# A change to a kernel

A Trainium2 kernel in raw Bass. Each change is traced through the code before it is run; then its result is given, and at the end why.

## The inputs

From the reference program:

~~~python
kernel_name = 'mk_conv_preact_d2_conv_nchw512_6dc32e'
_drawn_inputs = setup_inputs
def setup_inputs(seed: int = 0):
    np.random.seed(seed)
    _w = jnp.asarray
    def _rec_inputs():
        import jax
        import jax.numpy as jnp
        _gk = jax.random.key(seed)
        x = -9.26e-05 + 0.9999 * jax.random.normal(jax.random.fold_in(_gk, 1), (32, 512, 48, 48), jnp.float32)
        return x
    x = _rec_inputs()
    def _L0_conv_setup():
        import jax, jax.numpy as jnp
        import numpy as np
        K = 3
        M = 4
        key = jax.random.key(seed)
        ks = jax.random.split(key, 10)
        N, C, H, W = (32, 512, 48, 48)
        Cm = C // M
        P = 512
        sc = 0.05
        x = jax.random.normal(ks[0], (N, C, H, W), jnp.float32)
        Wc = jax.random.normal(ks[1], (Cm, C), jnp.float32) * sc
        bc = jax.random.normal(ks[2], (Cm,), jnp.float32) * sc
        Wkk = jax.random.normal(ks[3], (K * K,), jnp.float32) * sc
        bkk = jax.random.normal(ks[4], (K * K,), jnp.float32) * sc
        Wck = jax.random.normal(ks[5], (Cm, 2), jnp.float32) * sc
        bck = jax.random.normal(ks[6], (Cm,), jnp.float32) * sc
        b_ad = jax.random.normal(ks[7], (Cm,), jnp.float32) * sc
        Wf = jax.random.normal(ks[8], (P, Cm), jnp.float32) * sc
        bf = jax.random.normal(ks[9], (P,), jnp.float32) * sc
        return {'x': x, 'Wc': Wc, 'bc': bc, 'Wkk': Wkk, 'bkk': bkk, 'Wck': Wck, 'bck': bck, 'b_ad': b_ad, 'Wf': Wf, 'bf': bf}
    _L0_conv_all = _L0_conv_setup()
    _L0_conv_in = {k: v for k, v in _L0_conv_all.items() if k in ('Wc', 'bc', 'Wkk', 'bkk', 'Wck', 'bck', 'b_ad', 'Wf', 'bf', )}
    del _L0_conv_all
    def _L1_conv_setup():
        import jax, jax.numpy as jnp
        import numpy as np
        key = jax.random.key(seed)
        k1, k2 = jax.random.split(key)
        B, Cin, Cout, K, H, W = (32, 16, 16, 3, 256, 256)
        x = jax.random.normal(k1, (1, B * Cin, H, W), dtype=jnp.float32)
        kernels = jax.random.normal(k2, (B * Cout, Cin, K, K), dtype=jnp.float32)
        return {'x': x, 'kernels': kernels, 'batch_size': B}
    _L1_conv_all = _L1_conv_setup()
    _L1_conv_in = {k: v for k, v in _L1_conv_all.items() if k in ('kernels', )}
    del _L1_conv_all
    return {
        "x": x,
        "L0_conv_Wc": _L0_conv_in["Wc"],
        "L0_conv_bc": _L0_conv_in["bc"],
        "L0_conv_Wkk": _L0_conv_in["Wkk"],
        "L0_conv_bkk": _L0_conv_in["bkk"],
        "L0_conv_Wck": _L0_conv_in["Wck"],
        "L0_conv_bck": _L0_conv_in["bck"],
        "L0_conv_b_ad": _L0_conv_in["b_ad"],
        "L0_conv_Wf": _L0_conv_in["Wf"],
        "L0_conv_bf": _L0_conv_in["bf"],
        "L1_conv_kernels": _L1_conv_in["kernels"],
    }
def setup_inputs(seed=0):
    import zlib
    import numpy as np
    out = dict(_drawn_inputs(seed))
    spreads = {}
    factors = {'L0_conv_bc': 8.0,
     'L0_conv_Wkk': 64.0,
     'L0_conv_bkk': 27.782,
     'L0_conv_b_ad': 44.279,
     'L0_conv_bf': 24.515}
    for name, (base, spread) in spreads.items():
        noise = np.random.default_rng([zlib.crc32(name.encode()), seed]).standard_normal(out[name].shape)
        drawn = base * np.exp(spread * noise) if base else spread * noise
        out[name] = jnp.asarray(drawn.astype(out[name].dtype))
    for name, factor in factors.items():
        out[name] = (out[name] * factor).astype(out[name].dtype)
    return out
~~~

## The kernel

This version passes the check below. Parts that the changes do not touch are left out, as marked.

~~~python
from contextlib import ExitStack
import concourse.bass as bass
from concourse import mybir
F32 = mybir.dt.float32
F32R = mybir.dt.float32r
F16 = mybir.dt.float16
ALU = mybir.AluOpType
ACT = mybir.ActivationFunctionType
AX = mybir.AxisListType
P = 128
N, C, H, W = 32, 512, 48, 48
Q = C // P
PX = H * W
CM = 128
TAPS = 9
GC = 16
GQ = P // GC
G = C // GC
OR_ = 6
IR = OR_ + 2
NB = H // OR_
M6 = OR_ * GC
BW = NB * W
# ... lines 24 to 31 left out
XS_RING, HL_RING, U_RING = 5, 4, 2
C_BANKS = 3
X_SLOTS = 7
X1_SLOTS = 1
T_SLOTS = 3
T_SLOT = [0, 1, 2, 0]
UNITS = NT * Q
CUNITS = Q * OR_
PAIRS = G // 2
PER_CHUNK = PAIRS // Q
EARLY = {3: (0, 1), 4: (2, 3)}
# ... lines 43 to 48 stand in the diff
HALF = BAND // 2
# ... lines 50 to 55 stand in the diff
SECOND_ROOT_AT = 0
SPREAD_AFTER = 0
SCALES_BEFORE = 2
MOMENTS_AT = {3: (0, 0), 4: (0, 1)}
MAXIMA_AT = {5: 0}
PREP_MEANS_AT = 6
# ... lines 62 to 68 stand in the diff
X_HIGH_AFTER = {27: (0, 1), 29: (2, 3), 31: (4,)}
DYN_LOW_AT = 13
X_LOW_AT = {13: (0, 1), 14: (2, 3), 15: (4,)}
GATES = 2 * TAPS
def x_slot(c, odd):
    return c if c < 1 else c + 3 * odd
def partition_of(p):
    return GC * {0: 6, 7: 7}.get(p, p - 1)
CONSTS = 10
K_PARTS = 3
T_DMAS = 3
def build(nc, x, wct, bc, kks_in, wrow_in, b_ad, wft, bf, kt, out):
    x_d = x.rearrange("n (q p) h w -> n q p (h w)", q=Q)
    scratch = nc.dram_tensor("x1_rows", (N, Q, OR_, P, ROW), F32, kind="Internal").ap()
    sc_w = scratch.rearrange("n q k p m -> n q p k m")
    sc_m = scratch.rearrange("n q k p m -> n k p q m")
    sc_k = scratch.rearrange("n q k (c j) m -> n q (k c) j m", j=GQ)
    with ExitStack() as ctx:
        def sb(name, shape, dt=F32):
            return ctx.enter_context(nc.sbuf_tensor(name, shape, dt))
        def bank(name):
            return ctx.enter_context(nc.psum_tensor(name, [P, 512], F32))
        def sem(name):
            return ctx.enter_context(nc.semaphore(name))
        big = sb("big", [P, X_SLOTS * PX + T_SLOTS * GQ * BW])
        x1b = sb("x1b", [P, X1_SLOTS, OR_, BW])
        mrow = sb("mrow", [P, Q, W])
        fh = sb("fh", [P, H + 2, W + 2], F32R)
        fl = sb("fl", [P, H + 2, W + 2], F32R)
# ... lines 98 to 101 left out
        un = sb("un", [P, U_RING, NB, W])
        dynh = sb("dynh", [P, TAPS, CM], F32R)
        dynl = sb("dynl", [P, TAPS, CM], F32R)
# ... lines 105 to 110 left out
        gates = sb("gates", [P, CM])
        wrow = sb("dyn_rows", [P, TAPS * CM])
        ind = sb("ind", [P, GC, GQ])
        ones = sb("ones", [P, P])
        bmat = sb("bmat", [P, CM], F32R)
        onesr = sb("onesr", [P, W], F32R)
        ind8 = sb("ind8", [P, GQ])
# ... lines 118 to 123 left out
        bst = sb("bst", [P, Q, 2 * BANDS, 6])
        mv = sb("mv", [P, Q, 2])
        cent = sb("cent", [P, Q, GATES])
        mx = sb("mx", [P, Q, TAPS])
        negm = sb("negm", [P, Q])
        va = sb("va", [P, 6, Q])
        sums = sb("sums", [P, Q, OR_])
# ... lines 131 to 134 left out
        spread = sb("spread", [P, 2, Q, GQ])
        vt = sb("vt", [P, 5, G])
# ... lines 137 to 144 stand in the diff
        pool_const = sem("pool_const")
        group_const = sem("group_const")
# ... lines 147 to 149 left out
        k_lo = sem("k_lo")
        kmax_all = sem("kmax_all")
        kmax_part = sem("kmax_part")
        vec_const = sem("vec_const")
# ... lines 154 to 159 left out
        max_done = sem("max_done")
# ... lines 161 to 165 left out
        dyn_hi = sem("dyn_hi")
# ... lines 167 to 173 left out
        dyn_done = sem("dyn_done")
# ... lines 175 to 185 left out
        c_mm = sem("c_mm")
        x1_done = sem("x1_done")
        cen_done = sem("cen_done")
        sq_done = sem("sq_done")
# ... lines 190 to 194 left out
        out_done = sem("out_done")
        x_in = [sem(f"x_in{c}") for c in range(Q)]
        x1_out = [sem(f"x1_out{c}") for c in range(Q)]
        t_in = [sem(f"t_in{c}") for c in range(Q)]
# ... lines 199 to 205 stand in the diff
        xb = big[:, 0:X_SLOTS * PX].rearrange("p (s m) -> p s m", m=PX)
        tb = big[:, X_SLOTS * PX:].rearrange("p (a j b w) -> p a j b w", a=T_SLOTS, j=GQ, w=W)
        stage_flat = big[:, X_SLOTS * PX + T_SLOTS * GQ * BW - G * M6 * 3:]
        stage = stage_flat.rearrange("p (g m) -> p g m", m=M6)
        kh_flat = k_h[:, :, :, :].rearrange("p g t m -> p (g t m)")
        kl_flat = k_l[:, :, :, :].rearrange("p g t m -> p (g t m)")
        kt_once = un[:, :, :, :].rearrange("p a b w -> p (a b w)")[:, 0:kt.shape[0] * kt.shape[1] * kt.shape[2] // P]
        kt_flat = kt.rearrange("c g m -> (c g m)").rearrange("(p m) -> p m", p=P)
        def kernel_part(i):
# ... lines 215 to 222 stand in the diff
        def y_rows(half, k):
            return xs[:, half, 0:PX].rearrange("p (b k w) -> p k b w", k=OR_, w=W)[:, k]
        def pair_banks(p):
            return pb if p % 2 else pd
        def reached(eng, semaphore, value):
            if not isinstance(value, int) or value > 0:
                eng.wait_ge(semaphore, value)
        def images(eng, step):
            step(0, 0, d=False)
            step(1, 1)
            with nc.Fori(2, N - 2, 2, engines=[eng.engine], hint_back_edge=True) as n:
                step(n, 0)
                step(n + 1, 1)
            step(N - 2, 0)
            step(N - 1, 1, more=False)
        block = ctx.enter_context(nc.Block())
# ... lines 239 to 251 stand in the diff
                sp.dma_start(behind, mrow[:, :, :]).then_inc(behind_out, 16)
                sp.dma_start(ahead, mrow[:, :, :]).then_inc(ahead_out, 16)
# ... lines 254 to 260 stand in the diff
                sp.wait_ge(x1_out[c], written)
# ... lines 262 to 268 stand in the diff
                sp.dma_start(dst[0:M6], whole).then_inc(t_in[c], 16)
                sp.dma_start(dst[above:above + GC], over).then_inc(t_in[c], 16)
                sp.dma_start(dst[below:below + GC], under).then_inc(t_in[c], 16)
# ... lines 272 to 278 stand in the diff
                if not isinstance(n, int) or n >= 2:
                    store(n - 2, Q - 1)
                if more:
# ... lines 282 to 288 stand in the diff
                        load_t(n - 1, c)
# ... lines 290 to 305 stand in the diff
            for dst, src in ((wc[:, :, :], wct), (wf_once, wft), (wrow[0:GATES + 1, :], wrow_in), (kks[0:GATES, :], kks_in),
                             (gates[32:33, :], bc.rearrange("(a p) -> a p", a=1)),
# ... lines 308 to 310 left out
                sp.dma_start(dst, src).then_inc(const_in, 16)
            sp.wait_ge(bands_zero, 1)
            for p in range(IR):
                lo, hi = max(0, p - 2), min(OR_ - 1, p)
                k, at = partition_of(p), 2 - p + lo
                sp.dma_start(stage[k:k + GC, :, lo * GC:(hi + 1) * GC],
# ... lines 317 to 331 stand in the diff
            for c in range(1, Q):
                pool.memset(token[:, c:c + 1], 0.0).then_inc(stored[c], 16)
            pool.memset(ind[:, :, :], 1.0).then_inc(pool_const, 1)
            for n, sign in enumerate((1, -1)):
                pool.wait_ge(pool_const, n + 1)
                pool.affine_select(out=ind[:, :, :], in_=ind[:, :, :], compare_op=ALU.is_ge, fill=0.0, base=0,
                                   pattern=[[-sign * GQ, GC], [-sign, GQ]], channel_multiplier=sign).then_inc(pool_const, 1)
            pool.wait_ge(kmax_part, 1)
            pool.partition_all_reduce(kout[:, 1:2], kout[:, 0:1], P, bass.bass_isa.ReduceOp.max).then_inc(kmax_all, 1)
            for i in range(K_PARTS):
                pool.wait_ge(k_hi, i + 1)
                scaled, high, low = kernel_part(i)
                pool.tensor_tensor(low, scaled, high, ALU.subtract).then_inc(k_lo, 1)
            def d_groups(n, groups):
                for g in groups:
                    pool.wait_ge(hl_hi, n * G + g + 1)
                    pool.tensor_tensor(hl[:, g % HL_RING, 1, :, 1:W + 1], un[:, g % U_RING], hl[:, g % HL_RING, 0, :, 1:W + 1],
                                       ALU.subtract).then_inc(hl_lo, 1)
            def step(n, odd, d=True, more=True):
# ... lines 351 to 353 left out
            d_groups(N - 1, range(G))
        @block.scalar
        def _(act):
            def d_groups(n, groups):
                for g in groups:
                    if g % GQ == 0:
                        act.wait_ge(t_in[g // GQ], (n + 1) * 16 * T_DMAS)
# ... lines 361 to 367 stand in the diff
                    act.activation(hl[:, g % HL_RING, 0, :, 1:W + 1], un[:, g % U_RING], ACT.Copy).then_inc(hl_hi, 1)
            def x_high(n, odd, i):
# ... lines 370 to 376 left out
                act.activation(xs_at(0, i, nr * W), xb[:, x_slot(c, odd), r0 * W:(r0 + nr) * W], ACT.Identity,
                               bias=negm[:, c:c + 1]).then_inc(xs_hi, 1)
            def f_high(n, t):
                r0, nr = TILES[t]
                act.wait_ge(a_mm, n * UNITS + Q * (t + 1))
                act.activation(fh[:, r0 + 1:r0 + 1 + nr, 1:W + 1], pac[:, t % 2, 0:nr * W].rearrange("p (r w) -> p r w", w=W),
                               ACT.Relu).then_inc(f_hi, 1)
            def y_high(n, t):
                nr = TILES[t][1]
                act.wait_ge(b_mm, n * NT + t + 1)
                act.activation(xs_at(0, t, nr * W), pb[:, t % 2, 0:nr * W], ACT.Identity, bias=badc[:, 0:1]).then_inc(y_hi, 1)
            def square(n, c):
                act.wait_ge(x1_done, n * CUNITS + (c + 1) * OR_)
                if c == 0:
                    reached(act, var_done, n)
# ... lines 392 to 398 stand in the diff
                act.activation(va[:, 3, :], ps[:, 8:8 + Q], ACT.Sqrt, bias=eps[:, 0:1]).then_inc(sd_done, 1)
            def root_second(n):
# ... lines 401 to 403 left out
            def gate_rows(n):
                act.wait_ge(stat_mm, 3 * n + 3)
                act.activation(gates[0:GATES, :], ps[0:GATES, 128:128 + CM], ACT.Relu).then_inc(gates_relu, 1)
                act.wait_ge(gates_relu, n + 1)
                act.activation(gates[0:GATES, :], gates[0:GATES, :], ACT.Identity, bias=kks[0:GATES, 1:2],
# ... lines 409 to 419 stand in the diff
                act.activation(high, scaled, ACT.Copy).then_inc(k_hi, 1)
            def step(n, odd, d=True, more=True):
                for t in range(NT):
                    for i in range(t * Q, (t + 1) * Q):
                        if i >= AHEAD:
# ... lines 425 to 431 stand in the diff
                    y_high(n, t)
                    if t == SECOND_ROOT_AT and d:
                        root_second(n - 1)
                    if not d and t < K_PARTS:
                        kernels(t)
# ... lines 437 to 444 stand in the diff
                        gate_rows(n + 1)
                    if g == DYN_HIGH_AFTER and more:
# ... lines 447 to 460 stand in the diff
        @block.vector
        def _(vec):
            def chain(semaphore, n, per_image):
                count = [0]
                def go(ins):
                    count[0] += 1
                    assert count[0] <= per_image
                    ins.then_inc(semaphore, 1)
# ... lines 469 to 471 left out
            def memsets():
                vec.memset(f32(fh[:, :, :]), 0.0)
                vec.memset(f32(fl[:, :, :]), 0.0)
# ... lines 475 to 477 left out
                vec.memset(gates[:, :], 1.0)
                vec.memset(f32(bmat[:, :]), 0.0)
                vec.memset(eps[:, 0:1], EPS)
                vec.memset(eps[:, 1:2], EPS / XSCALE ** 2).then_inc(vec_const, 1)
            def groups():
                vec.wait_ge(pool_const, 3)
                vec.tensor_reduce(ind8[:, :], ind[:, :, :].rearrange("p c j -> p j c"), AX.X, ALU.add).then_inc(group_const, 1)
                vec.wait_ge(group_const, 1)
                vec.tensor_scalar(ind[:, :, :], ind8[:, :].unsqueeze(1).to_broadcast([P, GC, GQ]), 1.0 / GC, None,
                                  ALU.mult).then_inc(group_const, 1)
            def kernel_maximum():
                vec.wait_ge(const_in, CONSTS * 16)
                vec.tensor_reduce(kout[:, 0:1], kt_once, AX.X, ALU.max, apply_absolute_value=True).then_inc(kmax_part, 1)
            def constants():
                vec.wait_ge(vec_const, 1)
                vec.tensor_copy(bmat[0:1, :], bc_rows[0:1, 0, :])
                vec.tensor_copy(bmat[32:33, :], bc_rows[32:33, 0, :])
                go_const(vec.tensor_copy(wfh[:, :], wf_once))
# ... lines 496 to 501 stand in the diff
                vec.tensor_scalar(kout[:, 2:3], kout[:, 3:4], 1.0 / XSCALE, None, ALU.mult).then_inc(vec_const, 1)
            def inverse_root(out_, sd, half_v, go):
# ... lines 504 to 506 left out
                return vec.scalar_tensor_tensor(out=out_, in0=sd, scalar=1.5, in1=out_, op0=ALU.add, op1=ALU.mult)
            def moments(n, odd, c, parts=range(2 * BANDS)):
                vec.wait_ge(x_in[c], (n + 1) * 16)
                for i in parts:
                    ins = vec.bn_stats(bst[:, c, i, :], xb[:, x_slot(c, odd), i * HALF:(i + 1) * HALF])
                if parts[-1] == 2 * BANDS - 1:
                    ins.then_inc(bn_done, 1)
            def maxima(n, odd, c):
                for band in range(BANDS):
                    src = xb[:, x_slot(c, odd), band * BAND:(band + 1) * BAND]
                    ins = vec.tensor_reduce(mx[:, c, 3 * band:3 * band + 3], src.rearrange("p (r l w) -> p l r w", r=CELL, l=3),
                                            AX.XY, ALU.max)
# ... lines 519 to 527 stand in the diff
            def prep_variances(n):
                vec.wait_ge(stat_mm, 3 * n + 1)
                vec.tensor_scalar(negm[:, :], ps[:, 0:Q], -1.0, None, ALU.mult).then_inc(negm_done, 1)
                vec.wait_ge(negm_done, n + 1)
                vec.tensor_tensor(va[:, 0, :], mv[:, :, 0], negm[:, :], ALU.add).then_inc(dve_prep, 1)
                vec.wait_ge(dve_prep, PREP_LINKS * n + 1)
# ... lines 534 to 540 stand in the diff
                    at = [2]
                    def go(ins):
                        at[0] += 1
                        ins.then_inc(dve_prep, 1)
                        vec.wait_ge(dve_prep, PREP_LINKS * n + at[0])
                    vec.wait_ge(sd_done, n + 1)
                    go(vec.tensor_scalar(va[:, 4, :], ps[:, 8:8 + Q], EPS, -0.5, ALU.add, ALU.mult))
                    inverse_root(va[:, 5, :], va[:, 3, :], va[:, 4, :], go).then_inc(dve_prep, 1)
                    assert at[0] == 6
                elif step == 1:
                    vec.wait_ge(dve_prep, PREP_LINKS * n + 7)
                    vec.tensor_tensor(wcs[:, :, :], wc[:, :, :], va[:, 5, :].unsqueeze(2).to_broadcast([P, Q, CM]),
                                      ALU.mult).then_inc(stat_ready, 1)
                else:
                    vec.wait_ge(stat_ready, 3 * (n + 1))
                    vec.tensor_copy(wch[:, :, :], wcs[:, :, :]).then_inc(dve_prep, 1)
                    vec.wait_ge(dve_prep, PREP_LINKS * (n + 1))
# ... lines 558 to 564 stand in the diff
                vec.wait_ge(x1_done, (n + 1) * CUNITS)
                vec.tensor_reduce(vb[:, 0, :], sums[:, :, :], AX.X, ALU.add).then_inc(dve_stat, 1)
                vec.wait_ge(dve_stat, STAT_LINKS * n + 1)
                vec.tensor_scalar(nmean[:, :], vb[:, 0, :], -1.0 / PX, None, ALU.mult).then_inc(nmean_done, 1)
            def x1_group_means(n):
                vec.wait_ge(stat_mm2, 2 * n + 1)
                reached(vec, behind_out, n * 16)
                reached(vec, ahead_out, n * 16)
                vec.tensor_scalar(mrow[:, :, :], ps[:, 32:32 + Q].unsqueeze(2).to_broadcast([P, Q, W]), -1.0, None,
                                  ALU.mult).then_inc(mrow_done, 1)
                vec.tensor_tensor(vb[:, 1, :], ps[:, 32:32 + Q], nmean[:, :], ALU.subtract).then_inc(dve_stat, 1)
                vec.wait_ge(dve_stat, STAT_LINKS * n + 2)
                vec.tensor_tensor(vb[:, 2, :], vb[:, 1, :], vb[:, 1, :], ALU.mult).then_inc(dve_stat, 1)
                vec.wait_ge(cen_done, (n + 1) * Q)
                vec.tensor_tensor(vb[:, 3, :], cen[:, :], nmean[:, :], ALU.subtract).then_inc(dve_stat, 1)
                vec.wait_ge(dve_stat, STAT_LINKS * n + 4)
                vec.tensor_tensor(vb[:, 3, :], vb[:, 3, :], vb[:, 3, :], ALU.mult).then_inc(dve_stat, 1)
                vec.wait_ge(dve_stat, STAT_LINKS * n + 5)
                vec.tensor_tensor(vb[:, 2, :], vb[:, 2, :], vb[:, 3, :], ALU.subtract).then_inc(dve_stat, 1)
            def x1_variances(n):
                vec.wait_ge(sq_done, (n + 1) * Q)
                vec.wait_ge(dve_stat, STAT_LINKS * n + 6)
                vec.scalar_tensor_tensor(out=vb[:, 0, :], in0=m2[:, :], scalar=1.0 / PX, in1=vb[:, 2, :],
                                         op0=ALU.mult, op1=ALU.add).then_inc(var_done, 1)
                vec.wait_ge(var_done, n + 1)
                mask = ind8[:, :].unsqueeze(1).to_broadcast([P, Q, GQ])
                vec.tensor_tensor(spread[:, 0], nmean[:, :].unsqueeze(2).to_broadcast([P, Q, GQ]), mask, ALU.mult)
                vec.tensor_tensor(spread[:, 1], vb[:, 0, :].unsqueeze(2).to_broadcast([P, Q, GQ]), mask,
                                  ALU.mult).then_inc(stat_ready2, 1)
            SCALE_STEPS = 6
            def x1_scales(n, step):
                if step:
                    vec.wait_ge(dve_stat, STAT_LINKS * n + 6 + step)
                if step == 0:
                    vec.wait_ge(sd2_done, n + 1)
                    vec.tensor_scalar(vt[:, 1, :], ps[:, 96:96 + G], -0.5 * XSCALE ** -2, -0.5 * EPS * XSCALE ** -2, ALU.mult,
                                      ALU.add).then_inc(dve_stat, 1)
# ... lines 602 to 613 left out
            def x_low(n, odd, i):
# ... lines 615 to 617 left out
                vec.scalar_tensor_tensor(out=xs_at(1, i, nr * W), in0=xb[:, x_slot(c, odd), r0 * W:(r0 + nr) * W],
                                         scalar=negm[:, c:c + 1], in1=f32(xs_at(0, i, nr * W)),
                                         op0=ALU.add, op1=ALU.subtract).then_inc(xs_lo, 1)
            def f_low(n, t):
                r0, nr = TILES[t]
                vec.wait_ge(f_hi, n * NT + t + 1)
                if t == 0:
                    reached(vec, sq_done, n * Q)
                vec.scalar_tensor_tensor(out=fl[:, r0 + 1:r0 + 1 + nr, 1:W + 1],
                                         in0=pac[:, t % 2, 0:nr * W].rearrange("p (r w) -> p r w", w=W), scalar=0.0,
                                         in1=f32(fh[:, r0 + 1:r0 + 1 + nr, 1:W + 1]), op0=ALU.max,
                                         op1=ALU.subtract).then_inc(f_lo, 1)
            def y_low(n, t):
                nr = TILES[t][1]
                vec.wait_ge(y_hi, n * NT + t + 1)
                vec.scalar_tensor_tensor(out=xs_at(1, t, nr * W), in0=pb[:, t % 2, 0:nr * W], scalar=badc[:, 0:1],
                                         in1=f32(xs_at(0, t, nr * W)), op0=ALU.add, op1=ALU.subtract).then_inc(y_lo, 1)
            def residual(n, odd, u):
                c, k = divmod(u, OR_)
# ... lines 637 to 655 stand in the diff
                for t in range(NT):
                    for i in range(t * Q, (t + 1) * Q):
                        if i >= AHEAD:
                            x_low(n, odd, i)
# ... lines 660 to 665 stand in the diff
                y_low(n, 0)
                for t in range(1, NT):
# ... lines 668 to 670 left out
                    if more and t <= len(STATS_IN_B):
                        moments(n + 1, 1 - odd, STATS_IN_B[t - 1])
                        maxima(n + 1, 1 - odd, STATS_IN_B[t - 1])
                    y_low(n, t)
# ... lines 675 to 683 stand in the diff
                    if more and r in MAXIMA_AT:
                        maxima(n + 1, 1 - odd, MAXIMA_AT[r])
                    if more:
                        if r == PREP_MEANS_AT:
# ... lines 688 to 694 stand in the diff
                            prep_scaled(n + 1, 0)
                            prep_scaled(n + 1, 1)
                        if r == PREP_SCALED_AT + 1:
# ... lines 698 to 700 left out
                        if r == DYN_LOW_AT:
                            dyn_low(n + 1)
            memsets()
# ... lines 704 to 722 stand in the diff
                output(N - 1, p)
        @block.tensor
        def _(pe):
# ... lines 726 to 729 left out
            def a_tile(n, t):
# ... lines 731 to 733 left out
                acc = pac[:, t % 2, 0:nr * W]
                pe.matmul(acc.rearrange("p (r w) -> p r w", w=W), bmat[:, :], onesr[:, :].unsqueeze(1).to_broadcast([P, nr, W]),
# ... lines 736 to 741 left out
            def b_tile(n, t):
# ... lines 743 to 746 left out
                acc = pb[:, t % 2, 0:nr * W].rearrange("p (r w) -> p r w", w=W)
                for k in range(TAPS):
                    dy, dx = divmod(k, 3)
                    ins = three(acc, dynh[:, k, :], dynl[:, k, :], fh[:, r0 + dy:r0 + dy + nr, dx:dx + W],
                                fl[:, r0 + dy:r0 + dy + nr, dx:dx + W], k == 0, k == TAPS - 1)
                ins.then_inc(b_mm, 1)
            def c_unit(n, u):
# ... lines 754 to 756 left out
                if u >= C_BANKS:
                    pe.wait_ge(x1_done, n * CUNITS + u - C_BANKS + 1)
                three(pac[:, u % C_BANKS, 0:BW].rearrange("p (b w) -> p b w", w=W), wfh[:, c * P:(c + 1) * P], wfl[:, c * P:(c + 1) * P],
                      y_rows(0, k), y_rows(1, k), True, True).then_inc(c_mm, 1)
            def d_pair(n, p):
                reached(pe, out_done, n * PAIRS + p - 1)
                for g in (2 * p, 2 * p + 1):
                    pe.wait_ge(hl_lo, n * G + g + 1)
                    acc = pair_banks(p)[0:M6, g % 2, 0:BW].rearrange("p (b w) -> p b w", w=W)
                    s = g % HL_RING
                    for dx in range(3):
                        ins = three(acc, k_h[:, g, dx, :], k_l[:, g, dx, :], hl[:, s, 0, :, dx:dx + W], hl[:, s, 1, :, dx:dx + W],
                                    dx == 0, dx == 2)
                    ins.then_inc(d_mm, 1)
# ... lines 771 to 773 left out
            def group_variance(n):
                pe.wait_ge(stat_ready, 3 * n + 2)
                pe.matmul(ps[:, 8:8 + Q], ind_m, va[:, 2, :], start=True, stop=True).then_inc(stat_mm, 1)
            def kernel_inputs(n):
                pe.wait_ge(stat_ready, 3 * n + 3)
                pe.wait_ge(cent_done, n + 1)
                acc = ps[0:GATES, 128:128 + CM]
                for c in range(Q):
                    pe.matmul(acc, cent[:, c, :], wcs[:, c, :], start=c == 0, stop=False)
                pe.matmul(acc, f32(onesr[32:33, 0:GATES]), gates[32:33, :], start=False, stop=True).then_inc(stat_mm, 1)
# ... lines 784 to 790 stand in the diff
                pe.wait_ge(nmean_done, n + 1)
                pe.matmul(ps[:, 32:32 + Q], ind_m, nmean[:, :], start=True, stop=True).then_inc(stat_mm2, 1)
            def x1_spread(n):
                pe.wait_ge(stat_ready2, n + 1)
                pe.matmul(ps[:, 64:64 + 2 * G], ones[:, :], spread[:, :, :, :].rearrange("p a q j -> p (a q j)"),
# ... lines 796 to 804 stand in the diff
                    b_tile(n, t)
                    if t == SPREAD_AFTER and d:
# ... lines 807 to 820 stand in the diff
                        if r == GROUP_VARIANCE_AFTER:
                            group_variance(n + 1)
                        if r == KERNEL_INPUTS_AFTER:
                            kernel_inputs(n + 1)
                        if r == KERNELS_AFTER:
                            pe.wait_ge(x1_done, (n + 1) * CUNITS)
                            dyn_kernels(n + 1)
            ind_m = ind[:, :, :].rearrange("p c j -> p (c j)")
            pe.wait_ge(group_const, 2)
# ... lines 830 to 839 stand in the diff
def kernel(x, L0_conv_Wc, L0_conv_bc, L0_conv_Wkk, L0_conv_bkk, L0_conv_Wck, L0_conv_bck, L0_conv_b_ad, L0_conv_Wf,
# ... lines 841 to 844 left out
    kks = np.zeros((GATES, 2), np.float32)
    kks[0:TAPS, 0] = 1.0
    kks[TAPS:, 0] = np.asarray(L0_conv_Wkk)
    kks[TAPS:, 1] = np.asarray(L0_conv_bkk)
    wck = np.asarray(L0_conv_Wck)
    wrow = np.zeros((GATES + 1, TAPS, CM), np.float32)
    for k in range(TAPS):
        wrow[k, k] = wck[:, 1]
        wrow[TAPS + k, k] = wck[:, 0]
    wrow[GATES] = np.asarray(L0_conv_bck)
    laid_out = {
        "x": np.asarray(x).reshape(N, Q, GQ, GC, H, W).transpose(0, 1, 3, 2, 4, 5).reshape(N, C, H, W),
        "wct": np.asarray(L0_conv_Wc).reshape(CM, Q, GQ, GC).transpose(3, 2, 1, 0).reshape(P, Q, CM),
        "bc": np.asarray(L0_conv_bc),
        "kks": kks,
        "wrow": wrow.reshape(GATES + 1, TAPS * CM),
        "b_ad": np.asarray(L0_conv_b_ad),
        "wft": np.asarray(L0_conv_Wf).T.reshape(CM, Q, GQ, GC).transpose(0, 1, 3, 2).reshape(CM, C),
        "bf": np.asarray(L0_conv_bf).reshape(Q, GQ, GC).transpose(2, 1, 0).reshape(P, Q),
# ... lines 864 to 876 left out
~~~

## The check

Each version is built for the chip and then run in the instruction-level simulator with its race detector on. The run must end, and the outputs must be finite and agree with the reference within bounds. A version can fail by a data race, a semaphore race, a deadlock, NaN or inf, wrong values, a read of memory that it has not written, or a refusal by the build. The simulator fills memory that was never written with NaN and refuses most reads of bytes that still belong to an earlier tile.

## Change 1, to the kernel above

~~~diff
--- before.py
+++ after.py
@@ -43,6 +43,7 @@
 EARLY_GROUPS = 4
 AHEAD = XS_RING
 C_AT = {0: 0, 4: 1, 8: 2, 11: 3}
+C_AT_LAST = {0: 0, 2: 1, 4: 2, 6: 3}
 CELL = 16
 BANDS = H // CELL
 BAND = CELL * W
@@ -50,6 +51,11 @@
 STATS_IN_B = (1, 2, 3)
 STATS_LATE = (0,)
 SQUARE_AFTER = {6: 0, 14: 1, 22: 2}
+SQUARE_AFTER_LAST = {5: 0, 9: 1, 13: 2, 17: 3}
+SUMS_LAST = 7
+MEANS_LAST = 8
+GROUP_STATS_LAST = 10
+SPREAD_LAST = 12
 ROOT_AFTER = 23
 GATES_AFTER = 27
 DYN_HIGH_AFTER = 29
@@ -62,7 +68,7 @@
 GROUP_MEAN_AFTER = 7
 PREP_VARIANCES_AT = 8
 GROUP_VARIANCE_AFTER = 9
-PREP_SCALED_AT = 10
+PREP_SCALED_AT = 9
 KERNEL_INPUTS_AFTER = 11
 KERNELS_AFTER = 12
 X1_SUMS_AT = 12
@@ -137,8 +143,8 @@
         s_t = sb("s_t", [P, G])
         b_t = sb("b_t", [P, G])
         pac = ctx.enter_context(nc.psum_tensor("pac", [P, C_BANKS, 512], F32))
-        pb = ctx.enter_context(nc.psum_tensor("pb", [P, 2, 512], F32))
-        pd = ctx.enter_context(nc.psum_tensor("pd", [P, 2, 512], F32))
+        pbd = ctx.enter_context(nc.psum_tensor("pbd", [P, 4, 512], F32))
+        pb, pd = pbd[:, 0:2, :], pbd[:, 2:4, :]
         ps = bank("ps")
         const_in = sem("const_in")
         kt_in = sem("kt_in")
@@ -199,7 +205,8 @@
         stored = [sem(f"stored{c}") for c in range(Q)]
         def f32(ap):
             return ap.bitcast(F32)
-        dyn_acc = pac[:, :, 0:3 * CM]
+        def dyn_acc(n):
+            return pbd[:, 1:4, 0:3 * CM] if isinstance(n, int) and n == 0 else pac[:, :, 0:3 * CM]
         dynh_banks = dynh[:, :, :].rearrange("p (a k) m -> p a (k m)", a=C_BANKS)
         bc_rows = x1b[:, 0, 0, 0:2 * CM].rearrange("p (a m) -> p a m", a=2)
         wf_once = wcs[:, :, :].rearrange("p a b -> p (a b)")
@@ -215,8 +222,22 @@
             m = GQ * BW
             b = (2, 0, 1)[i]
             return stage_flat[:, b * m:(b + 1) * m], kh_flat[:, b * m:(b + 1) * m], kl_flat[:, b * m:(b + 1) * m]
-        def t_slot(c):
+        x_flat = big[:, 0:X_SLOTS * PX]
+        def is_step(n, k):
+            return isinstance(n, int) and n == k
+        def t_slot(n, c):
+            if is_step(n, N - 1):
+                if c < 2:
+                    at = 4 * PX + c * GQ * BW
+                    return x_flat[:, at:at + GQ * BW].rearrange("p (j b w) -> p j b w", j=GQ, w=W)
+                return tb[:, c - 1, :, :, :]
             return tb[:, T_SLOT[c], :, :, :]
+        def x1_home(n, c):
+            if is_step(n, 0) and c:
+                return tb[:, c - 1].rearrange("p j b w -> p (j b w)")[:, 0:OR_ * BW].rearrange("p (k m) -> p k m", k=OR_)
+            if is_step(n, N - 1) and c:
+                return xb[:, x_slot(c, 0), :].rearrange("p (k m) -> p k m", k=OR_)
+            return x1b[:, 0]
         def xs_at(half, i, m):
             lo = i % XS_RING * MAXW
             return xs[:, half, lo:lo + m]
@@ -239,13 +260,13 @@
         @block.sync
         def _(sp):
             def load_x(n, odd, c):
-                if isinstance(n, int) and n == 1 and c in STATS_IN_B:
+                if is_step(n, 1) and c in STATS_IN_B:
                     sp.wait_ge(max_done, Q)
                 sp.dma_start(xb[:, x_slot(c, odd), :], x_d[n, c]).then_inc(x_in[c], 16)
             def write_x1(n, c):
                 dst, made = sc_w[n, c, :, :, AT:AT + BW], n * CUNITS + (c + 1) * OR_
                 sp.wait_ge(x1_done, made)
-                sp.dma_start(dst, x1b[:, c % X1_SLOTS]).then_inc(x1_out[c], 16)
+                sp.dma_start(dst, x1_home(n, c)).then_inc(x1_out[c], 16)
             def write_means(n):
                 behind, ahead = sc_m[n, 0, :, :, AT + BW:AT + BW + W], sc_m[n, OR_ - 1, :, :, AT - W:AT]
                 sp.wait_ge(mrow_done, n + 1)
@@ -254,7 +275,7 @@
             def load_t(n, c):
                 written = (n + 1) * 16
                 above, below = partition_of(0), partition_of(IR - 1)
-                dst = t_slot(c).rearrange("p j b w -> p j (b w)")
+                dst = t_slot(n, c).rearrange("p j b w -> p j (b w)")
                 whole = sc_k[n, c, :, :, AT:AT + BW]
                 over = sc_k[n, c, M6 - GC:M6, :, AT - W:AT - W + BW]
                 under = sc_k[n, c, 0:GC, :, AT + W:AT + W + BW]
@@ -262,7 +283,13 @@
                 if c == 0:
                     sp.wait_ge(behind_out, written)
                     sp.wait_ge(ahead_out, written)
-                if T_SLOT[c] in T_SLOT[:c]:
+                if is_step(n, 0) and c < Q - 1:
+                    sp.wait_ge(x1_out[c + 1], 16)
+                    sp.wait_ge(sq_done, Q)
+                if is_step(n, N - 1):
+                    if c >= 2:
+                        sp.wait_ge(stored[c - 1], written)
+                elif T_SLOT[c] in T_SLOT[:c]:
                     sp.wait_ge(stored[T_SLOT.index(T_SLOT[c])], written)
                 else:
                     sp.wait_ge(stored[Q - 1 if c == 0 else c], written)
@@ -272,7 +299,12 @@
             def store(n, c):
                 dst, made = out[n, c], n * PAIRS + (c + 1) * PER_CHUNK
                 sp.wait_ge(out_done, made)
-                sp.dma_start(dst, t_slot(c)[0:M6].rearrange("p j b w -> p (j b w)")).then_inc(stored[c], 16)
+                sp.dma_start(dst, t_slot(n, c)[0:M6].rearrange("p j b w -> p (j b w)")).then_inc(stored[c], 16)
+            def store_pair(n, p):
+                at = 2 * p % GQ
+                sp.wait_ge(out_done, n * PAIRS + p + 1)
+                sp.dma_start(out[n, p // PER_CHUNK, :, at * BW:(at + 2) * BW],
+                             t_slot(n, p // PER_CHUNK)[0:M6, at:at + 2].rearrange("p j b w -> p (j b w)")).then_inc(stored[p // PER_CHUNK], 16)
             def step(n, odd, d=True, more=True):
                 if more:
                     load_x(n + 1, 1 - odd, 1)
@@ -282,7 +314,7 @@
                     load_x(n + 1, 1 - odd, 2)
                     load_x(n + 1, 1 - odd, 3)
                 if d:
-                    if isinstance(n, int) and n == 1:
+                    if is_step(n, 1):
                         sp.wait_ge(k_lo, K_PARTS)
                     write_means(n - 1)
                     for c in range(Q - 1):
@@ -290,16 +322,29 @@
                 write_x1(n, 0)
                 if more:
                     load_x(n + 1, 1 - odd, 0)
-                if d:
+                    if d:
+                        store(n - 1, 0)
+                    write_x1(n, 1)
+                    if d:
+                        load_t(n - 1, Q - 1)
+                        store(n - 1, 1)
+                    write_x1(n, 2)
+                    if d:
+                        store(n - 1, 2)
+                    write_x1(n, 3)
+                else:
+                    write_x1(n, 1)
                     store(n - 1, 0)
-                write_x1(n, 1)
-                if d:
+                    write_x1(n, 2)
                     load_t(n - 1, Q - 1)
+                    write_x1(n, 3)
                     store(n - 1, 1)
-                write_x1(n, 2)
-                if d:
+                    write_means(n)
+                    load_t(n, 0)
+                    load_t(n, 1)
+                    load_t(n, 2)
                     store(n - 1, 2)
-                write_x1(n, 3)
+                    load_t(n, 3)
             for c in range(Q):
                 sp.dma_start(xb[:, x_slot(c, 0), :], x_d[0, c]).then_inc(x_in[c], 16)
             sp.wait_ge(vec_const, 1)
@@ -317,15 +362,12 @@
                              kt[:, :, at * GC:(at + hi - lo + 1) * GC]).then_inc(kt_in, 16)
             images(sp, step)
             store(N - 2, Q - 1)
-            write_means(N - 1)
             for c in range(Q - 1):
-                load_t(N - 1, c)
-            store(N - 1, 0)
-            load_t(N - 1, Q - 1)
-            for c in range(1, Q):
                 store(N - 1, c)
+            for p in range(PAIRS - PER_CHUNK, PAIRS):
+                store_pair(N - 1, p)
             for c in range(Q):
-                sp.wait_ge(stored[c], (N + 1 if c else N) * 16)
+                sp.wait_ge(stored[c], (N, N + 1, N + 1, N + PER_CHUNK)[c] * 16)
         @block.gpsimd
         def _(pool):
             pool.memset(stage, 0.0).then_inc(bands_zero, 1)
@@ -361,7 +403,7 @@
                     if g == 0:
                         act.wait_ge(st_done, n + 1)
                     reached(act, hl_lo, n * G + g - U_RING + 1)
-                    act.activation(un[:, g % U_RING], t_slot(g // GQ)[:, g % GQ], ACT.Identity,
+                    act.activation(un[:, g % U_RING], t_slot(n, g // GQ)[:, g % GQ], ACT.Identity,
                                    bias=b_t[:, g:g + 1], scale=s_t[:, g:g + 1]).then_inc(u_done, 1)
                     act.wait_ge(u_done, n * G + g + 1)
                     reached(act, d_mm, n * G + g - HL_RING + 1)
@@ -392,7 +434,7 @@
                 act.activation(cen[:, c:c + 1], sums[:, c, 0:1], ACT.Copy, scale=-1.0 / BW).then_inc(cen_done, 1)
                 act.wait_ge(cen_done, n * Q + c + 1)
                 reached(act, sq_done, n * Q + c)
-                act.activation(fl[:, 1:H + 1, 1:W + 1], x1b[:, c % X1_SLOTS].rearrange("p k (b w) -> p (k b) w", w=W), ACT.Square,
+                act.activation(fl[:, 1:H + 1, 1:W + 1], x1_home(n, c).rearrange("p k (b w) -> p (k b) w", w=W), ACT.Square,
                                bias=cen[:, c:c + 1], accum_out=m2[:, c:c + 1]).then_inc(sq_done, 1)
             def root_first(n):
                 act.wait_ge(stat_mm, 3 * n + 2)
@@ -409,11 +451,11 @@
                                scale=kks[0:GATES, 0:1]).then_inc(gates_done, 1)
             def dyn_high(n):
                 act.wait_ge(dyn_mm, n + 1)
-                act.activation(dynh_banks, dyn_acc, ACT.Relu).then_inc(dyn_hi, 1)
+                act.activation(dynh_banks, dyn_acc(n), ACT.Relu).then_inc(dyn_hi, 1)
             def kernels(i):
                 if i == 0:
                     act.wait_ge(kt_in, IR * 16)
-                    act.wait_ge(vec_const, 2)
+                    act.wait_ge(vec_const, 3)
                 scaled, high, _ = kernel_part(i)
                 act.activation(scaled, scaled, ACT.Copy, scale=kout[:, 0:1]).then_inc(k_scaled, 1)
                 act.wait_ge(k_scaled, i + 1)
@@ -425,7 +467,12 @@
                             x_high(n, odd, i)
                     if t:
                         f_high(n, t - 1)
+                    if is_step(n, 0) and t == 2:
+                        act.wait_ge(const_in, CONSTS * 16)
+                        gate_rows(0)
                 f_high(n, NT - 1)
+                if is_step(n, 0):
+                    dyn_high(0)
                 for t in range(NT):
                     if t in EARLY and d:
                         d_groups(n - 1, EARLY[t])
@@ -437,8 +484,9 @@
                 for g in range(EARLY_GROUPS, G):
                     if d:
                         d_groups(n - 1, [g])
-                    if g in SQUARE_AFTER:
-                        square(n, SQUARE_AFTER[g])
+                    squares = SQUARE_AFTER if more else SQUARE_AFTER_LAST
+                    if g in squares:
+                        square(n, squares[g])
                     if g == ROOT_AFTER and more:
                         root_first(n + 1)
                     if g == GATES_AFTER and more:
@@ -447,14 +495,12 @@
                         dyn_high(n + 1)
                     for i in X_HIGH_AFTER.get(g, ()) if more else ():
                         x_high(n + 1, 1 - odd, i)
-                square(n, Q - 1)
+                if more:
+                    square(n, Q - 1)
             act.wait_ge(vec_const, 1)
             root_first(0)
-            act.wait_ge(const_in, CONSTS * 16)
-            gate_rows(0)
             for i in range(AHEAD):
                 x_high(0, 0, i)
-            dyn_high(0)
             images(act, step)
             root_second(N - 1)
             d_groups(N - 1, range(G))
@@ -496,6 +542,8 @@
                 vec.tensor_tensor(wfl[:, :], wf_once, f32(wfh[:, :]), ALU.subtract)
                 go_const(vec.tensor_tensor(bc_rows[32:33, 1, :], bc_rows[32:33, 0, :], f32(bmat[32:33, :]), ALU.subtract))
                 go_const(vec.tensor_copy(bmat[32:33, :], bc_rows[32:33, 1, :]))
+                vec.sem_inc(vec_const, 1)
+            def kernel_scales():
                 vec.wait_ge(kmax_all, 1)
                 go_const(vec.tensor_scalar(kout[:, 3:4], kout[:, 1:2], 1e-30, 1.0 / WSCALE, ALU.max, ALU.mult))
                 go_const(vec.reciprocal(kout[:, 0:1], kout[:, 3:4]))
@@ -519,9 +567,8 @@
                 ins.then_inc(max_done, 1)
             PREP_LINKS = 8
             def prep_means(n):
-                vec.wait_ge(max_done, Q * (n + 1))
                 vec.wait_ge(bn_done, Q * (n + 1))
-                vec.tensor_copy(cent[:, :, 0:TAPS], mx[:, :, :])
+                vec.tensor_copy(va[:, 4, 0:1], bst[:, 0, 0, 0:1])
                 for c in range(Q):
                     ins = vec.bn_aggr(mv[:, c, :], bst[:, c].rearrange("p t s -> p (t s)"))
                 ins.then_inc(stat_ready, 1)
@@ -534,7 +581,9 @@
                 vec.tensor_tensor(va[:, 1, :], va[:, 0, :], va[:, 0, :], ALU.mult).then_inc(dve_prep, 1)
                 vec.wait_ge(dve_prep, PREP_LINKS * n + 2)
                 vec.tensor_tensor(va[:, 2, :], va[:, 1, :], mv[:, :, 1], ALU.add).then_inc(stat_ready, 1)
-                vec.tensor_tensor(cent[:, :, 0:TAPS], cent[:, :, 0:TAPS], negm[:, :].unsqueeze(2).to_broadcast([P, Q, TAPS]), ALU.add)
+            def centred(n):
+                vec.wait_ge(max_done, Q * (n + 1))
+                vec.tensor_tensor(cent[:, :, 0:TAPS], mx[:, :, :], negm[:, :].unsqueeze(2).to_broadcast([P, Q, TAPS]), ALU.add)
                 vec.tensor_copy(cent[:, :, TAPS:GATES], va[:, 0, :].unsqueeze(2).to_broadcast([P, Q, TAPS])).then_inc(cent_done, 1)
             def prep_scaled(n, step):
                 if step == 0:
@@ -558,7 +607,7 @@
                     vec.tensor_tensor(wcl[:, :, :], wcs[:, :, :], f32(wch[:, :, :]), ALU.subtract).then_inc(wc_done, 1)
             def dyn_low(n):
                 vec.wait_ge(dyn_hi, n + 1)
-                vec.scalar_tensor_tensor(out=dynl[:, :, :].rearrange("p (a k) m -> p a (k m)", a=C_BANKS), in0=dyn_acc, scalar=0.0, in1=f32(dynh_banks),
+                vec.scalar_tensor_tensor(out=dynl[:, :, :].rearrange("p (a k) m -> p a (k m)", a=C_BANKS), in0=dyn_acc(n), scalar=0.0, in1=f32(dynh_banks),
                                          op0=ALU.max, op1=ALU.subtract).then_inc(dyn_done, 1)
             STAT_LINKS = 11
             def x1_means(n):
@@ -637,19 +686,24 @@
                 if k == 0:
                     if c == 0:
                         reached(vec, x1_out[Q - 1], n * 16)
-                    else:
+                        if is_step(n, 1):
+                            for before in range(Q - 1):
+                                vec.wait_ge(x1_out[before], 16)
+                    elif is_step(n, 0):
+                        vec.wait_ge(k_lo, K_PARTS)
+                    elif not is_step(n, N - 1):
                         vec.wait_ge(x1_out[c - 1], (n + 1) * 16)
                     reached(vec, sq_done, n * Q + c)
                 vec.wait_ge(c_mm, n * CUNITS + u + 1)
                 vec.scalar_tensor_tensor(
-                    out=x1b[:, c % X1_SLOTS, k, :].rearrange("p (b w) -> p b w", w=W),
+                    out=x1_home(n, c)[:, k, :].rearrange("p (b w) -> p b w", w=W),
                     in0=pac[:, u % C_BANKS, 0:BW].rearrange("p (b w) -> p b w", w=W), scalar=bfc[:, c:c + 1],
                     in1=xb[:, x_slot(c, odd), :].rearrange("p (b k w) -> p k b w", k=OR_, w=W)[:, k],
                     op0=ALU.add, op1=ALU.add, accum_out=sums[:, c, k:k + 1]).then_inc(x1_done, 1)
             def output(n, p):
                 vec.wait_ge(d_mm, n * G + 2 * (p + 1))
                 at = 2 * p % GQ
-                dst = t_slot(p // PER_CHUNK)[0:M6, at:at + 2].rearrange("p j b w -> p j (b w)")
+                dst = t_slot(n, p // PER_CHUNK)[0:M6, at:at + 2].rearrange("p j b w -> p j (b w)")
                 vec.scalar_tensor_tensor(out=dst, in0=pair_banks(p)[0:M6, :, 0:BW], scalar=kout[0:M6, 2:3], in1=dst,
                                          op0=ALU.mult, op1=ALU.add).then_inc(out_done, 1)
             def step(n, odd, d=True, more=True):
@@ -660,6 +714,10 @@
                     if t:
                         f_low(n, t - 1)
                 f_low(n, NT - 1)
+                if is_step(n, 0):
+                    dyn_low(0)
+                    kernel_maximum()
+                    kernel_scales()
                 if d:
                     x1_group_means(n - 1)
                     x1_variances(n - 1)
@@ -675,9 +733,16 @@
                 for r in range(PAIRS):
                     if d:
                         output(n - 1, r)
-                    if r in C_AT:
-                        for u in range(C_AT[r] * OR_, (C_AT[r] + 1) * OR_):
+                    chunks = C_AT if more else C_AT_LAST
+                    if r in chunks:
+                        for u in range(chunks[r] * OR_, (chunks[r] + 1) * OR_):
                             residual(n, odd, u)
+                    if not more:
+                        if r == SUMS_LAST:
+                            x1_means(n)
+                        if r == GROUP_STATS_LAST:
+                            x1_group_means(n)
+                            x1_variances(n)
                     if more and r in MOMENTS_AT:
                         c, part = MOMENTS_AT[r]
                         moments(n + 1, 1 - odd, c, range(part * BANDS, (part + 1) * BANDS))
@@ -688,7 +753,8 @@
                             prep_means(n + 1)
                         if r == PREP_VARIANCES_AT:
                             prep_variances(n + 1)
-                    if r == X1_SUMS_AT:
+                            centred(n + 1)
+                    if more and r == X1_SUMS_AT:
                         x1_means(n)
                     if more:
                         if r == PREP_SCALED_AT:
@@ -704,19 +770,19 @@
             groups()
             for c in range(Q):
                 moments(0, 0, c)
-                maxima(0, 0, c)
+                if c < Q - 1:
+                    maxima(0, 0, c)
             prep_means(0)
-            kernel_maximum()
             prep_variances(0)
+            vec.wait_ge(const_in, CONSTS * 16)
             constants()
             for i in range(3):
                 prep_scaled(0, i)
             for i in range(AHEAD):
                 x_low(0, 0, i)
-            dyn_low(0)
+            maxima(0, 0, Q - 1)
+            centred(0)
             images(vec, step)
-            x1_group_means(N - 1)
-            x1_variances(N - 1)
             for i in range(SCALE_STEPS):
                 x1_scales(N - 1, i)
             for p in range(PAIRS):
@@ -784,7 +850,7 @@
             def dyn_kernels(n):
                 pe.wait_ge(gates_done, n + 1)
                 for i in range(C_BANKS):
-                    ins = pe.matmul(dyn_acc[:, i, :], gates[0:GATES + 1, :], wrow[0:GATES + 1, i * 3 * CM:(i + 1) * 3 * CM],
+                    ins = pe.matmul(dyn_acc(n)[:, i, :], gates[0:GATES + 1, :], wrow[0:GATES + 1, i * 3 * CM:(i + 1) * 3 * CM],
                                     start=True, stop=True)
                 ins.then_inc(dyn_mm, 1)
             def x1_group_means(n):
@@ -796,9 +862,16 @@
                           start=True, stop=True).then_inc(stat_mm2, 1)
             def step(n, odd, d=True, more=True):
                 pe.wait_ge(wc_done, n + 1)
-                pe.wait_ge(dyn_done, n + 1)
+                if not is_step(n, 0):
+                    pe.wait_ge(dyn_done, n + 1)
                 for t in range(NT):
                     a_tile(n, t)
+                    if is_step(n, 0) and t == 1:
+                        kernel_inputs(0)
+                    if is_step(n, 0) and t == 3:
+                        dyn_kernels(0)
+                if is_step(n, 0):
+                    pe.wait_ge(dyn_done, 1)
                 if d:
                     reached(pe, out_done, (n - 1) * PAIRS)
                 for t in range(NT):
@@ -807,14 +880,17 @@
                         x1_spread(n - 1)
                 for r in range(PAIRS):
                     if d:
-                        if isinstance(n, int) and n == 1 and r == 0:
+                        if is_step(n, 1) and r == 0:
                             pe.wait_ge(k_lo, K_PARTS)
                         d_pair(n - 1, r)
-                    if r in C_AT:
-                        for u in range(C_AT[r] * OR_, (C_AT[r] + 1) * OR_):
+                    chunks = C_AT if more else C_AT_LAST
+                    if r in chunks:
+                        for u in range(chunks[r] * OR_, (chunks[r] + 1) * OR_):
                             c_unit(n, u)
-                    if r == PAIRS - 1:
+                    if r == (PAIRS - 1 if more else MEANS_LAST):
                         x1_group_means(n)
+                    if not more and r == SPREAD_LAST:
+                        x1_spread(n)
                     if more:
                         if r == GROUP_MEAN_AFTER:
                             group_mean(n + 1)
@@ -830,10 +906,7 @@
             group_mean(0)
             group_variance(0)
             pe.wait_ge(vec_const, 2)
-            kernel_inputs(0)
-            dyn_kernels(0)
             images(pe, step)
-            x1_spread(N - 1)
             for p in range(PAIRS):
                 d_pair(N - 1, p)
 INPUTS = ["x", "wct", "bc", "kks", "wrow", "b_ad", "wft", "bf", "kt"]
~~~

### Trace

1. Hunks in order.
- Constants: `C_AT_LAST`, `SQUARE_AFTER_LAST` and four last-image positions are added; `PREP_SCALED_AT` goes from 10 to 9.
- PSUM: `pb`, `pd` become views of `pbd` (4 banks).
- `dyn_acc(n)`: image 0 uses `pbd` banks 1..3, others `pac`.
- `t_slot(n, c)`, `x1_home(n, c)`: new homes in images 0 and 31.
- SP: `load_t` waits, `store_pair`, a last-step order, final counts on `stored`.
- ACT: `vec_const` 3, `gate_rows(0)` and `dyn_high(0)` moved into image 0, last squares.
- DVE: `kernel_scales` and `centred` split off, new `residual` waits, last statistics moved into step 31.
- PE: `kernel_inputs(0)`, `dyn_kernels(0)` inside the A tiles, `x1_spread` at r=12 of step 31.

2. PSUM space and operands. `pac` 3, `pbd` 4, `ps` 1: eight banks. `dyn_acc(0)` is [128, 3, 384], as the `pac` form was, one bank per matmul. Does anything else use `pbd` then? Image 0 has `d=False`, so no `d_pair`; `b_tile(0,1)` uses bank 1, but `pe.wait_ge(dyn_done, 1)` stands before the B loop, and `dyn_low` reads after `dyn_hi`. ACT, DVE and PE are therefore serial on those banks.

3. Image 0 startup: is there a cycle? PE runs `a_tile(0,0)`, `a_tile(0,1)` (units 0..7), then `kernel_inputs(0)`, needing `stat_ready` 3 and `cent_done` 1. DVE gives both before `images`: `prep_scaled(0,1)`, then `centred(0)` after five `x_low`. ACT at t=2 issues units 8..11 (ring of 5, so `a_mm` up to 7), `f_high(0,1)`, then `gate_rows(0)`, which needs `stat_mm` 3. PE's t=3 `dyn_kernels(0)` needs `gates_done` 1. ACT reaches `dyn_high(0)` after its last `f_high`; DVE reaches `dyn_low(0)` after its last `f_low`. The chain runs forward only.

4. Constants. Does a consumer lose its `const_in` wait? DVE now waits before `constants()`; earlier `prep_means(0)` and `prep_variances(0)` use no constants. ACT waits inside t=2, before `kks`; `root_first` needs only `eps`. PE's `gates[32:33]` follows `vec_const` 2, and `wrow` follows `gates_done`.

5. `vec.sem_inc(vec_const, 1)` is a sequencer increment, which the Trainium skill's PSUM page warns is no completion signal by itself. What precedes it is `go_const(vec.tensor_copy(bmat[32:33...]))`. The tail of `chain` is left out; the dependent pairs, such as `bc_rows[32:33, 1, :]` written and then read by the next `go_const`, need `go` to wait after each instruction. With that the last copy, and the in-order ones before it, are finished. Counts: memsets 1, `sem_inc` 2, `kernel_scales` 3; PE waits 2, `kernels(0)` waits 3. The unseen tail leaves some risk.

6. `kernel_maximum` now follows phase A. `kt_once` lies in `un`, first rewritten by `d_groups(0)` in image 1, so it still holds. Pool answers `kmax_part` without waiting on later DVE work. ACT's `kernels` in B of image 0 waits for 3, then Pool raises `k_lo`.

7. Image 0 homes. `stage` is 32*96*3 = 9216 floats and `tb` is 3*3072 = 9216, so chunks 1..3 write exactly over the stage. `elif is_step(n, 0): vec.wait_ge(k_lo, K_PARTS)` puts these writes after the last stage read. Then `load_t(0, c)` for c<3 overwrites slot c, holding chunk c+1: it waits `x1_out[c + 1]` 16 and `sq_done` 4, covering both readers. In image 1, chunk 0 rewrites `x1b`; only image 0's chunk 0 lived there, and `x1_out[0]` 16 is among the new waits.

8. `prep_means` and `centred`. The copy into `va[:, 4, 0:1]` takes the place of the removed copy; `bst` is covered by `bn_done`, and `va[:, 4]` is rewritten in `prep_scaled` after PE has answered `stat_ready`. `centred(n)` waits `max_done` 4(n+1); chunks 1..3 come from B and chunk 0 from r=5. `negm_done` and `dve_prep` were waited on in `prep_variances`. Is PE still reading the previous `cent`? DVE has seen `stat_mm` 3n+1, past `kernel_inputs(n-1)`.

9. `PREP_SCALED_AT` 9: DVE waits at r=9 on `sd_done`, issued after ACT's g=23. Group 23 needs `d_mm` 23-4+1 = 20, pair 9, which DVE's own `output` 9 already required. `square(n, 2)` after g=22 needs chunk 2's residual, at r=8. PE's `group_variance` follows pair 9 and needs `stat_ready` from r=8. Every producer is earlier. Step 2 falls at r=10, before `KERNEL_INPUTS_AFTER` 11; no deadlock here.

10. Image 31 buffers. It is odd: its x is in slots 0, 4, 5, 6. Homes for chunks 1..3 are slots 1, 2, 3, image 30's x, already consumed, with no load of image 32. T chunks 0 and 1 use floats 9216..15360, below 16128, on slots 4..6. Could a residual still read those? `load_t(31, 0)` follows `write_means(31)`, which waits `mrow_done` 32, after every `x1_done` of image 31. Chunks 2 and 3 use `tb` 1 and 2, held by image 30's chunks 1 and 2: `stored[c - 1]` at 512 equals the memset's 16 plus 31 stores.

11. Image 31 schedule. Residual chunks fall at r=0,2,4,6; chunk c needs `sq_done` 124+c. Squares come after g=5,9,13,17. At r=2 `output` needs group 5, after which ACT squares chunk 0, whose residual was r=0; r=4 with g=9 and r=6 with g=13 match. DVE `x1_means` r=7, PE means r=8, DVE r=10 needs `square` 3 (g=17), PE spread r=12. SP's order also advances: `store(30,0)` needs r=3, `load_t(30,3)` then has `stored[0]`, `store(30,1)` needs r=7, `load_t(31,2)` has `stored[1]`, and `store(30,2)` comes before `load_t(31,3)`.

12. Statistics in that step. `dve_stat` still counts 1+5+5 = 11. `spread` and `vb` of image 30 were consumed before `x1_scales(30)`, and `ps[:, 64:128]` by it, before its outputs, as far as printed; those call lines are left out. PE's write of `ps` at r=12 waits `stat_ready2`, after DVE's read of `ps[:, 32:36]`.

13. Tail. `stored[3]` gets 1+31+4 = 36 units of 16, matching `N + PER_CHUNK`; `stored[0]` 32, the others 33. Pairs 12..15 map to `at` 0,2,4,6 and cover the chunk once. `x1_scales(31)` rewrites `s_t` after output 15 of image 30, hence after ACT's last use.

14. No fault was found. The riskiest new access is the T load over image 31's x in slots 4..6, closed by `sp.wait_ge(mrow_done, n + 1)`. The residue is the unseen end of `chain` under `sem_inc`. The forecast is a pass.

Verdict before the run: it passes the check (chance of passing: 82 in 100).

### Result

The version passed the check.

## Why change 1 passed

A near version failed with a data race:

~~~text
RaceCondition: Single-core race (core 0)
WRITE(x1b) without proper synchronization with prior op WRITE(x1b) which is DVE instruction #263, but this WRITE is only synchronized with DVE instructions through #261.
[cut]
~~~

From that version to this one:

~~~diff
--- before.py
+++ after.py
@@ -688,6 +688,6 @@
                         reached(vec, x1_out[Q - 1], n * 16)
                         if is_step(n, 1):
-                            for k in range(Q - 1):
-                                vec.wait_ge(x1_out[k], 16)
+                            for before in range(Q - 1):
+                                vec.wait_ge(x1_out[before], 16)
                     elif is_step(n, 0):
                         vec.wait_ge(k_lo, K_PARTS)
~~~

The place that could most easily have broken is `residual`. There `c, k = divmod(u, OR_)` sets the row, and image 1 adds a loop of waits before `x1_home(n, c)[:, k, :]`, the `in1` row and `sums[:, c, k:k + 1]` use it. The passing line `for before in range(Q - 1):` leaves `k` alone.

In the near version `for k in range(Q - 1):` ends with `k` = 2. Unit 0 of image 1 then writes row 2 of `x1b`, and unit 2 writes row 2 again. The message names two WRITEs of `x1b` on DVE, #263 being the earlier; the pair is likely these two units. Unit 2 waits only `c_mm`, and `if u >= C_BANKS:` makes PE wait on `x1_done` from unit 3 on, so nothing orders unit 2 behind unit 0. With `before`, the six units write six different rows and need no such order. The rule, that a name read later must not be rebound by a loop between, comes from the code; that two DVE writes of `x1b` are unordered comes from the message, and which units they are is read from the code and the one differing name.

Row 0 would also keep image 0's data, and `sums` column 0 would not be renewed, so values would be wrong without the race report too (not run).

On a chip. No chip run of this version is shown, and a pass in the simulator leaves that open.

The trace in hindsight. The forecast was right, but no step reads the name of the loop variable in `residual`. Step 7 looked at those waits only for their counts ("`x1_out[0]` 16 is among the new waits").

Step 7 has a false phrase: "chunks 1..3 write exactly over the stage". Each chunk writes 6*384 = 2304 of a slot's 3072 floats, so 6912 of the stage's 9216. The `k_lo` wait covers them all the same.

Step 5 infers the waits in `go` from left-out lines. Step 3's ring waits and step 12's five scale increments also rest on left-out lines. The pass settles the doubt about `vec.sem_inc(vec_const, 1)` for the simulator only.

To carry over. When waits are added in a loop inside a function that already holds unpacked indices, check that the loop variable does not rebind an index used later in the access patterns.
